# A change to a kernel

A Trainium2 kernel in Tile. Each change is traced through the code before it is run; then its result is given, and at the end why.

## The inputs

From the reference program:

~~~python
kernel_name = 'mk_recurrent_d2_jaxref_r8_9585d6'
~~~

The reference program's inputs, by name, type and shape:

~~~text
L0_attn_x: float32 [4, 512, 128]
L0_attn_Wq: float32 [128, 1024]
L0_attn_Wk: float32 [128, 1024]
L0_attn_Wv: float32 [128, 1024]
L0_attn_Wo: float32 [1024, 128]
L0_attn_betas: float32 [1, 16, 1, 64]
L0_attn_memory0: float32 [1, 16, 64, 64]
L0_attn_z0: float32 [1, 16, 1, 64]
L0_ffn_Wr: float32 [128, 8]
L0_ffn_Wg: float32 [8, 128, 64]
L0_ffn_Wu: float32 [8, 128, 64]
L0_ffn_Wd: float32 [8, 64, 128]
L0_ffn_Sg: float32 [128, 128]
L0_ffn_Su: float32 [128, 128]
L0_ffn_Sd: float32 [128, 128]
L0_ffn_expert_bias: float32 [8]
L1_attn_Wq: float32 [128, 128]
L1_attn_bq: float32 [128]
L1_attn_Wk: float32 [128, 128]
L1_attn_bk: float32 [128]
L1_attn_Wv: float32 [128, 128]
L1_attn_bv: float32 [128]
L1_attn_Wo: float32 [128, 128]
L1_attn_bo: float32 [128]
L1_attn_phase_modulators: float32 [16, 16]
L1_attn_interference_weights: float32 [16]
L1_ffn_wg1: float32 [128, 32]
L1_ffn_bg1: float32 [32]
L1_ffn_wg2: float32 [32, 8]
L1_ffn_w_in: float32 [8, 128, 256]
L1_ffn_w_out: float32 [8, 256, 128]
~~~

## The kernel

This version passes the check below. Parts that the changes do not touch are left out, as marked.

~~~python
import math
from contextlib import ExitStack
import numpy as np
import concourse.bass as bass
import concourse.tile as tile
from concourse import bass_isa, mybir
from concourse.masks import make_identity
from concourse._compat import with_exitstack
F32 = mybir.dt.float32
I32 = mybir.dt.int32
BF16 = mybir.dt.bfloat16
U32 = mybir.dt.uint32
AF = mybir.ActivationFunctionType
ALU = mybir.AluOpType
AX = mybir.AxisListType
PSUM = bass.MemoryType.PSUM
P = 128
B, S, D = 4, 512, 128
NT = 16
EPS = 1e-5
H0, DK, LSEG = 16, 64, 64
NEG = -1e30
SUM_MIN, SUM_MAX = 1e-25, 1e30
CUT = 600.0
NE, F0 = 8, 64
HF, G1 = 256, 32
H1, D1, WL = 16, 8, 16
WC = 8
KERR = 2.7e-18 * 1000000.0
SCALE1 = 1.0 / math.sqrt(D1)
COS_IS_ONE = 2.0**-13
A = 0.325
LIMIT = 0.65
NF = 3
POLY = 6
STRIP = 50
ROWS1 = 65
MEET = (((0, 0), (0, 1), (1, 0), (1, 1)), ((0, 2), (2, 0), (1, 2), (2, 1)))
MAGIC = 1.5 * 2.0**23
TWO_PI = 6.283185
def channel_weights():
    s = LIMIT * np.cos((np.arange(161) + 0.5) * np.pi / 161)
    a = (1 - np.cos((np.arange(81) + 0.5) * np.pi / 81)) / 2
    parts = [np.exp(f * A * s) for f in (1, 2, 3)] + [s * s, s, np.ones_like(s)]
    c = np.linalg.lstsq(np.stack(parts, 1), np.exp(np.outer(s, a)), rcond=1e-15)[0]
    return np.polynomial.chebyshev.chebfit(2 * a - 1, c.T, POLY).T
def bc(ap, axis, n):
    shape = list(ap.shape)
    return ap.unsqueeze(axis).to_broadcast(shape[:axis] + [n] + shape[axis:])
class Kernel:
    def __init__(self, ctx, tc, ins, out):
        self.ctx, self.tc, self.nc, self.i, self.out = ctx, tc, tc.nc, ins, out
    def tiles_of(self, x, n):
        b, g, p = n // 4, (n // 2) % 2, n % 2
        return x[b].rearrange("(g q p t) d -> g p q t d", g=2, q=32, p=2, t=4)[g, p]
    def load_first(self, pool, pool_attn):
# ... lines 57 to 60 left out
        self.wr = pool.tile([P, NE], F32, name="wr")
        nc.gpsimd.dma_start(out=self.wr, in_=i["L0_ffn_Wr"])
        self.ebias = pool.tile([P, NE], F32, name="ebias")
        nc.gpsimd.dma_start(out=self.ebias, in_=i["L0_ffn_expert_bias"].partition_broadcast(P))
        self.sg = pool.tile([P, 128], F32, name="sg")
        nc.gpsimd.dma_start(out=self.sg, in_=i["L0_ffn_Sg"])
        self.su = pool.tile([P, 128], F32, name="su")
        nc.gpsimd.dma_start(out=self.su, in_=i["L0_ffn_Su"])
        self.sd = pool.tile([P, D], F32, name="sd")
        nc.gpsimd.dma_start(out=self.sd, in_=i["L0_ffn_Sd"])
        self.wg = pool.tile([P, NE, F0], F32, name="wg")
        nc.sync.dma_start(out=self.wg, in_=i["L0_ffn_Wg"].rearrange("e d f -> d e f"))
        self.wu = pool.tile([P, NE, F0], F32, name="wu")
        nc.sync.dma_start(out=self.wu, in_=i["L0_ffn_Wu"].rearrange("e d f -> d e f"))
        self.wd = pool.tile([P, NE // 2, D], F32, name="wd")
# ... lines 76 to 79 left out
        for w in ("Wq", "Wk", "Wv"):
            t = pool_attn.tile([P, H0 * DK], F32, name=f"l0{w}")
            nc.sync.dma_start(out=t, in_=i[f"L0_attn_{w}"])
            self.wqkv.append(t)
        self.wo = pool_attn.tile([P, H0, D], F32, name="l0wo")
# ... lines 85 to 89 left out
        be = i["L0_attn_betas"][0, :, 0].rearrange("(hp a p) v -> a p hp v", a=2, p=2)
        self.gate = pool_attn.tile([P, 4, 2, DK], F32, name="gate")
# ... lines 92 to 97 left out
    def load_memory(self, pool):
# ... lines 99 to 102 left out
        for k in range(3):
            t = pool.tile([P, 4, 2, 2, DK + 1], F32, name=f"mz{k}")
# ... lines 105 to 111 left out
        self.cap = pool.tile([P, 2, LSEG], F32, name="cap")
# ... lines 113 to 120 left out
    def load_memory_any(self, pool):
        nc, i = self.nc, self.i
        self.mz0 = pool.tile([P, 4, 2, DK + 1], F32, name="mz0")
# ... lines 124 to 130 left out
        self.mask = pool.tile([P, LSEG], F32, name="mask")
# ... lines 132 to 138 left out
    def load_second_any(self, pool, keep):
        nc, i = self.nc, self.i
        for w in ("q", "k"):
            t = pool.tile([P, 4, 4, 32], F32, name=f"l1w{w}")
# ... lines 143 to 146 left out
            bt = pool.tile([P, 4], F32, name=f"l1b{w}")
# ... lines 148 to 152 left out
        self.wv = pool.tile([P, D], F32, name="l1wv")
        nc.sync.dma_start(out=self.wv, in_=i["L1_attn_Wv"])
        self.bv = pool.tile([P, D], F32, name="l1bv")
        nc.gpsimd.dma_start(out=self.bv, in_=i["L1_attn_bv"].partition_broadcast(P))
        self.w1["o"] = keep.tile([P, D], F32, name="l1wo")
        nc.sync.dma_start(out=self.w1["o"], in_=i["L1_attn_Wo"])
    def load_second(self, pool):
        nc, i = self.nc, self.i
        self.w1, self.b1, self.wt, self.bt = {}, {}, {}, {}
        for w in ("q", "k", "v"):
            self.w1[w] = pool.tile([P, D], F32, name=f"l1w{w}")
            nc.sync.dma_start(out=self.w1[w], in_=i[f"L1_attn_W{w}"])
            flat = pool.tile([P, D], F32, name=f"l1b{w}f")
            nc.gpsimd.dma_start(out=flat, in_=i[f"L1_attn_b{w}"].partition_broadcast(P))
            self.wt[w] = pool.tile([P, D], F32, name=f"l1w{w}t")
            self.bt[w] = pool.tile([P, D], F32, name=f"l1b{w}t")
# ... lines 169 to 173 left out
            if w != "v":
                self.b1[w] = pool.tile([P, 1], F32, name=f"l1b{w}")
                nc.gpsimd.dma_start(out=self.b1[w], in_=i[f"L1_attn_b{w}"].unsqueeze(1))
        self.b1["o"] = pool.tile([P, D], F32, name="l1bo")
        nc.gpsimd.dma_start(out=self.b1["o"], in_=i["L1_attn_bo"].partition_broadcast(P))
        self.pm = pool.tile([P, WL, H1], F32, name="pm")
# ... lines 180 to 182 left out
        self.iw = pool.tile([P, WL], F32, name="iw")
# ... lines 184 to 186 left out
        self.pm_hw = pool.tile([P, 2], F32, name="pm_hw")
        self.iw_hw = pool.tile([P, 1], F32, name="iw_hw")
        phases = i["L1_attn_phase_modulators"].rearrange("w (q m o) -> o q w m", o=2, q=4)
        self.wo_rep = pool.tile([P, 4, D], F32, name="wo_rep")
# ... lines 191 to 202 left out
    def load_experts(self, pool):
        nc, i = self.nc, self.i
        self.wg1 = pool.tile([P, G1], F32, name="wg1")
        nc.gpsimd.dma_start(out=self.wg1, in_=i["L1_ffn_wg1"])
        self.bg1 = pool.tile([G1, 1], F32, name="bg1")
        nc.gpsimd.dma_start(out=self.bg1, in_=i["L1_ffn_bg1"].unsqueeze(1))
        self.wg2 = pool.tile([G1, NE], F32, name="wg2")
        nc.gpsimd.dma_start(out=self.wg2, in_=i["L1_ffn_wg2"])
        self.w_in = pool.tile([P, NE, HF], F32, name="w_in")
        nc.sync.dma_start(out=self.w_in, in_=i["L1_ffn_w_in"].rearrange("e d h -> d e h"))
        self.w_out = pool.tile([P, NE, 2, D], F32, name="w_out")
# ... lines 214 to 217 left out
    def layernorm(self, pool, psum, layer):
        nc = self.nc
        mv = pool.tile([P, NT, 2], F32, name=f"mv{layer}")
        for n in range(NT):
            st = pool.tile([P, 6], F32, name=f"st{layer}_{n}", tag="st", bufs=3)
            nc.vector.bn_stats(st, self.x[:, n, :])
            nc.vector.bn_aggr(mv[:, n, :], st)
        rstd = pool.tile([P, NT], F32, name=f"rstd{layer}")
        nc.scalar.activation(rstd, mv[:, :, 1], AF.Sqrt, bias=self.eps)
        nc.vector.reciprocal(rstd, rstd)
        xnT = self.top.tile([P, NT, P], F32, name=f"xnT{layer}", tag="xnT")
        for b in range(B):
            pt = psum.tile([P, 4, P], F32, name=f"lnt{layer}_{b}", tag="t", bufs=2)
            for k in range(4):
                n = b * 4 + k
                xn = pool.tile([P, D], F32, name=f"xn{layer}_{n}", tag="xn", bufs=4)
# ... lines 234 to 240 left out
    def top_two(self, pool, vals, layer):
        nc = self.nc
        top = pool.tile([P, NT, 8], F32, name=f"top{layer}")
        idx = pool.tile([P, NT, 8], U32, name=f"idx{layer}")
# ... lines 245 to 247 left out
        idf = pool.tile([P, NT, 2], F32, name=f"idf{layer}")
        nc.vector.tensor_copy(idf, idx[:, :, 0:2])
        at = []
        for k in range(2):
            m = pool.tile([P, NT, NE], F32, name=f"at{layer}_{k}")
# ... lines 253 to 257 left out
    def pin(self, ins):
        return self.tc.keep_in_program_order(ins)
    def mm1(self, *args, **kw):
        return self.pin(self.nc.tensor.matmul(*args, **kw))
    def act1(self, *args, **kw):
        return self.pin(self.nc.scalar.activation(*args, **kw))
    def vec1(self, ins):
        return self.pin(ins)
    def ffn0(self, xnT):
        nc, tc = self.nc, self.tc
        g0 = self.top.tile([P, NT, D], F32, name="g0", tag="g")
        with tc.tile_pool(name="f0", bufs=1) as pool, tc.tile_pool(
            name="f0p", bufs=1, space=PSUM
        ) as psum:
            lp = psum.tile([P, NT, NE], F32, name="lp0", tag="sh")
# ... lines 273 to 276 left out
            lg = pool.tile([P, NT, NE], F32, name="lg0")
            nc.vector.tensor_tensor(lg, lp, bc(self.ebias, 1, NT), ALU.add)
            top, at = self.top_two(pool, lg, 0)
            ex = pool.tile([P, NT], F32, name="ex")
            nc.vector.tensor_tensor(ex, top[:, :, 1], top[:, :, 0], ALU.subtract)
            nc.scalar.activation(ex, ex, AF.Exp)
            p1 = pool.tile([P, NT], F32, name="p1")
            nc.vector.tensor_scalar_add(p1, ex, 1.0)
            nc.vector.reciprocal(p1, p1)
            p2 = pool.tile([P, NT], F32, name="p2")
            nc.vector.tensor_mul(p2, ex, p1)
            rw = pool.tile([P, NT, NE], F32, name="rw")
# ... lines 289 to 291 left out
            for b in range(B):
                toks = xnT[:, b * 4 : b * 4 + 4, :]
                def glu(w_gate, w_up, name):
                    pg = psum.tile([P, 4, P], F32, name=f"pg{name}", tag="pg", bufs=2)
                    pu = psum.tile([P, 4, P], F32, name=f"pu{name}", tag="pu", bufs=2)
                    nc.tensor.matmul(pg, lhsT=w_gate, rhs=toks, start=True, stop=True)
                    nc.tensor.matmul(pu, lhsT=w_up, rhs=toks, start=True, stop=True)
                    h = pool.tile([P, 4, P], F32, name=f"h{name}", tag="h", bufs=3)
                    nc.scalar.activation(h, pg, AF.Silu)
                    nc.vector.tensor_mul(h, h, pu)
                    return h
                acc = pool.tile([P, 4, D], F32, name=f"acc0_{b}", tag="acc", bufs=2)
                h = glu(self.sg, self.su, f"s{b}")
                sh = psum.tile([P, 4, D], F32, name=f"sh{b}", tag="sh")
# ... lines 306 to 310 left out
                for j in range(NE // 2):
# ... lines 312 to 316 left out
                    for r in range(2):
                        e, half = 2 * j + r, slice(r * 64, r * 64 + 64)
                        eo = psum.tile([P, 4, D], F32, name=f"eo{b}_{e}", tag=f"eo{r}")
# ... lines 320 to 332 left out
    def attn0(self, xnT, g0):
        nc, tc = self.nc, self.tc
        halves = [slice(0, 64), slice(64, 128)]
        self.sums0 = self.late.tile([P, 2, 2, 4], F32, name="sums0")
        nc.vector.memset(self.sums0, 1.0)
        with tc.tile_pool(name="a0", bufs=2) as pool, tc.tile_pool(
            name="a0p", bufs=1, space=PSUM
        ) as psum:
            nc.scalar.activation(self.gate, self.gate, AF.Sigmoid)
            gate2 = pool.tile([P, 4, 2, DK], F32, name="gate2", bufs=1)
            nc.vector.tensor_scalar(gate2, self.gate, -1.0, 1.0, ALU.mult, ALU.add)
            vone = []
            for k in range(3):
                t = pool.tile([P, 4, 2, DK + 1], F32, name=f"vone{k}", bufs=1)
# ... lines 347 to 349 left out
            def wide(name):
                return psum.tile([P, 2, S], F32, name=name, tag="w", bufs=3)
            def narrow(name):
                return psum.tile([P, S], F32, name=name, tag="t", bufs=2)
            def project(h):
                if h >= 2 * B:
                    return []
                qkv[h] = dst = [
                    pool.tile([P, 32, 64], F32, name=f"pj{h}_{wi}", tag=f"pj{wi}")
# ... lines 359 to 377 left out
            def blocks(n, w):
                s = n % 4
                return qkv[n // 4][w][:, s * 8 : s * 8 + 8, :]
            def scores(n):
# ... lines 382 to 391 left out
                e = pool.tile([P, 2, 4, P], F32, name=f"E{n}", tag="E")
# ... lines 393 to 399 left out
            def last(n):
                return n % 8 == 7
            def elu_exp(n, w):
                t = pool.tile([P, 8, 64], F32, name=f"elu{w}{n}", tag=f"elu{w}")
                self.vec1(nc.vector.tensor_scalar_min(t, blocks(n, w), 0.0))
                self.act1(t, t, AF.Exp)
                seg[n][w] = t
            def elu(n, w):
                t = seg[n][w]
                self.vec1(nc.vector.scalar_tensor_tensor(
                    t, blocks(n, w), 0.0, t, ALU.max, ALU.add
                ))
            def key_sums(n):
                z = pool.tile([P, 8], F32, name=f"zs{n}", tag="zs")
                self.vec1(nc.vector.tensor_reduce(z, seg[n][1], AX.X, ALU.add))
                seg[n]["z"] = z
            def turn(n, src, name):
                ps = narrow(f"{name}{n}").rearrange("p (hp c) -> p hp c", hp=4)
                for hp in range(4):
                    self.pin(nc.tensor.transpose(
                        ps[:, hp], src[:, 2 * hp : 2 * hp + 2, :].rearrange("d a j -> d (a j)"),
                        self.ident,
                    ))
                return ps.rearrange("p hp (x d) -> p hp x d", x=2)
            def keys(n):
                t = pool.tile([P, 4, 2, DK], F32, name=f"sk{n}", tag="sk")
                self.act1(t, turn(n, seg[n][1], "pk"), AF.Copy)
                seg[n]["sk"] = t
            def values(n):
                t = vone[n % 3]
                self.act1(t[:, :, :, 0:DK], turn(n, blocks(n, 2), "pv"), AF.Copy)
            def heads(ps):
                return ps[:, :, 0 : 4 * (DK + 1)].rearrange("p x (y v) -> p x y v", v=DK + 1)
            def over(t):
                return t.rearrange("p (x hp) y d -> p x (hp y) d", x=2)
            def divided(ps, t, r, sums):
                self.vec1(nc.vector.reciprocal(r, sums))
                self.vec1(nc.vector.tensor_tensor(
                    over(t), heads(ps)[:, :, :, 0:DK], bc(r, 3, DK), ALU.mult
                ))
            def memory(n):
# ... lines 441 to 450 left out
                t = seg[n]["t1"] = pool.tile([P, 4, 2, DK], F32, name=f"t1{n}", tag="t1")
                r = pool.tile([P, 2, 4], F32, name=f"rm{n}", tag="rm")
# ... lines 453 to 479 left out
            def attend(n):
# ... lines 481 to 489 left out
                sums = pool.tile([P, 2, 4], F32, name=f"rd{n}", tag="rd")
# ... lines 491 to 495 left out
                t = pool.tile([P, 4, 2, DK], F32, name=f"t2{n}", tag="t2")
# ... lines 497 to 500 left out
            def attended(n):
                if n % 4 == 0:
                    attT[n // 4] = pool.tile([P, 4, 4, P], F32, name=f"attT{n}", tag="attT")
                ps = narrow(f"pa{n}").rearrange("p (hp c) -> p hp c", hp=4)
                for hp in range(4):
                    self.pin(nc.tensor.transpose(
                        ps[:, hp, :], seg[n]["att"][:, hp].rearrange("i p v -> i (p v)"),
                        self.ident,
                    ))
                self.act1(attT[n // 4][:, n % 4], ps, AF.Copy)
            def output(h):
# ... lines 512 to 520 left out
                sg = pool.tile([P, 2, D], F32, name=f"sg{h}", tag="sg")
# ... lines 522 to 569 left out
    def ffn1(self, xnT, between=()):
        nc, tc = self.nc, self.tc
        between = list(between)
        g1 = self.top.tile([P, NT, D], F32, name="g1", tag="g")
        with tc.tile_pool(name="f1", bufs=1) as pool, tc.tile_pool(
            name="f1p", bufs=1, space=PSUM
        ) as psum:
            lp = psum.tile([P, NT, NE], F32, name="lp1", tag="lp")
            for b in range(B):
                pg = psum.tile([P, 4, P], F32, name=f"pgr{b}", tag="ph", bufs=3)
# ... lines 580 to 583 left out
                gT = pool.tile([G1, 4, P], F32, name=f"gT{b}", tag="gT", bufs=2)
# ... lines 585 to 590 left out
            pb = pool.tile([P, NT, NE], F32, name="pb")
            sm = pool.tile([P, NT], F32, name="sm")
# ... lines 593 to 599 left out
            gw = pool.tile([P, NT, NE], F32, name="gw")
# ... lines 601 to 603 left out
            acc = pool.tile([P, NT, D], F32, name="acc1")
            done = None
            for b in range(B):
                toks = xnT[:, b * 4 : b * 4 + 4, :]
                for e in range(NE):
# ... lines 609 to 611 left out
                    h = pool.tile([P, 2, 4, P], F32, name=f"h1_{b}_{e}", tag="h", bufs=3)
                    for c in range(2):
                        ph = psum.tile([P, 4, P], F32, name=f"ph{b}_{e}_{c}", tag="ph", bufs=3)
# ... lines 615 to 619 left out
                    eo = psum.tile([P, 4, D], F32, name=f"eo1_{b}_{e}", tag="eo", bufs=3)
# ... lines 621 to 642 left out
    def cos_turns(self, out, turns, tmp):
        nc = self.nc
        nc.vector.tensor_scalar(tmp, turns, 0.25, MAGIC, ALU.add, ALU.add)
        nc.vector.scalar_tensor_tensor(tmp, tmp, MAGIC, turns, ALU.subtract, ALU.subtract)
        nc.scalar.activation(out, tmp, AF.Sin, bias=self.half_pi[: out.shape[0]], scale=-TWO_PI)
    def scales1(self, pool, keep):
        nc = self.nc
        nc.vector.tensor_scalar_mul(self.pm, self.pm, 1.0 / (2.0 * math.pi))
        tmp = pool.tile([P, WL, H1], F32, name="pmt")
        self.cos_turns(self.pm, self.pm, tmp)
        self.scl = keep.tile([P, H1, WL], F32, name="scl")
        nc.vector.scalar_tensor_tensor(
            self.scl.rearrange("p h w -> p w h"), self.pm, SCALE1, self.pm, ALU.mult, ALU.mult
        )
        nc.vector.tensor_scalar_mul(self.iw, self.iw, 1.0 / WL)
    def chebyshev(self, pool, a2, name):
        nc = self.nc
        rows, n = a2.shape
        t = pool.tile([rows, POLY + 1, n], F32, name=f"t{name}")
        nc.vector.memset(t[:, 0], 1.0)
        nc.vector.tensor_scalar_add(t[:, 1], a2, -1.0)
        for k in range(2, POLY + 1):
            nc.vector.scalar_tensor_tensor(
                t[:, k], t[:, 1], 2.0, t[:, k - 1], ALU.mult, ALU.mult
            )
            nc.vector.tensor_sub(t[:, k], t[:, k], t[:, k - 2])
        return t
    def mixing1(self, pool, keep):
        nc = self.nc
        w = channel_weights()
        self.to_den = keep.tile([P, 2, 4, 4, WL], F32, name="to_den")
        self.to_mix = keep.tile([P, 2, 2, 4, 32], F32, name="to_mix")
        nc.gpsimd.memset(self.to_mix, 0.0)
        self.diag = keep.tile([P, 4, 4], F32, name="diag")
        r = pool.tile([P, 1], F32, name="r")
# ... lines 678 to 682 left out
        of = {}
        for each in (32, WL, D1):
            m = pool.tile([P, 4], F32, name=f"of{each}")
            nc.gpsimd.memset(m, 1.0)
            for at in range(0, P, each * 4):
                part = m[at : at + each * 4]
                nc.gpsimd.affine_select(
                    out=part, in_=part, pattern=[[-each, 4]], compare_op=ALU.is_ge, fill=0.0,
                    base=0, channel_multiplier=1,
                )
                nc.gpsimd.affine_select(
                    out=part, in_=part, pattern=[[each, 4]], compare_op=ALU.is_ge, fill=0.0,
                    base=each - 1, channel_multiplier=-1,
                )
            of[each] = m
        self.count = keep.tile([P, 4, 4], F32, name="count")
        nc.gpsimd.memset(self.count, 0.0)
        nc.gpsimd.memset(self.count[64:65, 2], 1.0)
        nc.vector.tensor_scalar_mul(self.count[0:32, 1], of[D1][0:32], SCALE1)
        nc.vector.tensor_scalar_mul(self.count[32:64, 0], of[D1][32:64], SCALE1**2)
        for at in range(0, P, 32):
            rows = slice(at, at + 32)
            nc.vector.tensor_scalar_mul(
                self.count[rows, 3], of[D1][rows], SCALE1**2 * (1.0 if at == 96 else 2.0)
            )
        cw = pool.tile([P, 6, POLY + 1], F32, name="cw")
# ... lines 709 to 711 left out
        a2 = pool.tile([P, H1 * WL], F32, name="a2")
        nc.vector.tensor_scalar_mul(a2, self.scl.rearrange("p h w -> p (h w)"), 2.0 / SCALE1)
        t = self.chebyshev(pool, a2, "hw")
        for x in range(2):
            own = pool.tile([P, POLY + 1], F32, name=f"own{x}")
            for j in range(3):
                sel = pool.tile([P, 1], F32, name=f"sel{x}_{j}")
# ... lines 719 to 721 left out
                else:
                    nc.vector.scalar_tensor_tensor(
                        own, cw[:, 3 * x + j], sel, own, ALU.mult, ALU.add
                    )
            acc = pool.tile([P, H1 * WL], F32, name=f"acc_{x}")
            nc.vector.tensor_scalar_mul(acc, t[:, 0], own[:, 0:1])
            for k in range(1, POLY + 1):
                nc.vector.scalar_tensor_tensor(
                    acc, t[:, k], own[:, k : k + 1], acc, ALU.mult, ALU.add
                )
            nc.vector.tensor_tensor(
                self.to_den[:, x], acc.rearrange("p (q u w) -> p u q w", u=4, q=4),
                bc(bc(of[32], 1, 4), 3, WL), ALU.mult,
            )
        turns = pool.tile([P, 2], F32, name="turns")
        nc.vector.tensor_scalar_mul(turns, self.pm_hw, 1.0 / (2.0 * math.pi))
        tmp = pool.tile([P, 2], F32, name="turns_t")
        self.cos_turns(turns, turns, tmp)
        b2 = pool.tile([P, 2], F32, name="b2")
        nc.vector.scalar_tensor_tensor(b2, turns, 2.0, turns, ALU.mult, ALU.mult)
        t = self.chebyshev(pool, b2, "u")
        c = pool.tile([P, 6, 2], F32, name="c6")
        part = pool.tile([P, 6, 2], F32, name="c6p")
        for k in range(POLY + 1):
            nc.vector.tensor_tensor(
                part if k else c, bc(cw[:, :, k], 2, 2), bc(t[:, k], 1, 6), ALU.mult
            )
            if k:
                nc.vector.tensor_add(c, c, part)
        nc.vector.tensor_scalar(c, c, self.iw_hw, 1.0 / WL, ALU.mult, ALU.mult)
        for x in range(2):
            for j in range(3):
                ch = pool.tile([P, 2, 4], F32, name=f"ch{x}_{j}")
                nc.vector.tensor_tensor(
                    ch, bc(c[:, 3 * x + j], 2, 4), bc(of[WL], 1, 2), ALU.mult
                )
                nc.vector.tensor_copy(
                    self.to_mix[:, x, :, :, 9 * j : 9 * j + D1], bc(ch, 3, D1)
                )
    def begin1(self):
        nc, keep = self.nc, self.keep1
        self.bounds = keep.tile([P, 2 * B * H1 + 2], F32, name="bounds")
        self.feat = keep.tile([P, 16, ROWS1 + P], F32, name="feat")
        nc.gpsimd.memset(self.feat[:, :, ROWS1 - 1 : ROWS1], 1.0)
        self.sets1 = []
        for k in range(2):
            strip = keep.tile([P, 4, H1, STRIP], F32, name=f"strip{k}")
            nc.gpsimd.memset(strip, 0.0)
            nc.gpsimd.memset(strip[:, :, :, 26:27], 1.0)
            lin = keep.tile([P, 2, 4, 4, 32], F32, name=f"lin{k}")
            nc.gpsimd.memset(lin, 0.0)
            self.sets1.append((strip, lin))
        self.rows1 = keep.tile([P, 4, S], F32, name="rows1")
        nc.gpsimd.memset(self.rows1[64:65], 1.0)
        self.rows2 = keep.tile([P, 4, S], F32, name="rows2")
        self.now1, self.banks1, self.inv1, self.prod1 = {}, {}, {}, {}
    def prepare1(self, b, xnT):
        nc, pool, psum = self.nc, self.a1q, self.a1qp
        toks = xnT[:, b * 4 : b * 4 + 4, :]
        strip, lin = self.sets1[b % 2]
        norms = self.bounds[:, 0 : 2 * B * H1].rearrange("p (a b h) -> p a b h", a=2, b=B)
        now = self.now1[b] = {"strip": strip, "lin": lin}
        def tokens(w):
            def pe():
                ps = psum.tile([P, 4, D], F32, name=f"pt{w}{b}", tag="prep")
                for k in range(4):
                    self.mm1(
                        ps[:, k, :], lhsT=xnT[:, b * 4 + k, :], rhs=self.wt[w],
                        start=True, stop=True,
                    )
                return ps
            def rest(ps):
                if w == "v":
                    self.vec1(nc.vector.tensor_tensor(
                        strip[:, :, :, 18:26], ps.rearrange("p k (h d) -> p k h d", d=D1),
                        bc(self.bt[w].rearrange("p (h d) -> p h d", d=D1), 1, 4), ALU.add,
                    ))
                    return
                t = pool.tile([P, 4 * H1, D1], F32, name=f"tok{w}{b}", tag="tok")
                self.vec1(nc.vector.tensor_tensor(
                    t.rearrange("p (k h) d -> p k (h d)", k=4), ps, bc(self.bt[w], 1, 4), ALU.add
                ))
                sq = pool.tile([P, 4 * H1, D1], F32, name=f"tsq{w}{b}", tag="tsq")
                nc.gpsimd.tensor_mul(sq, t, t)
                size = pool.tile([P, 4, H1], F32, name=f"size{w}{b}", tag="size")
                self.vec1(nc.vector.tensor_reduce(
                    size.rearrange("p k h -> p (k h)"), sq, AX.X, ALU.add
                ))
                self.vec1(nc.vector.tensor_reduce(
                    norms[:, int(w == "k"), b], size.rearrange("p k h -> p h k"), AX.X, ALU.max
                ))
                if w == "q":
                    return
                fours = "p (g r) d -> p g (r d)"
                nc.gpsimd.tensor_copy(self.feat[:, :, 0:32], t.rearrange(fours, r=4))
                nc.gpsimd.tensor_copy(self.feat[:, :, 32:64], sq.rearrange(fours, r=4))
                twice = pool.tile([P, 4 * H1, 2 * D1], F32, name=f"twice{b}", tag="twice")
                for k in range(2):
                    nc.gpsimd.tensor_copy(twice[:, :, k * D1 : (k + 1) * D1], t)
                for d in range(1, 5):
                    at = ROWS1 + 32 * (d - 1)
                    nc.gpsimd.tensor_mul(
                        self.feat[:, :, at : at + 32].rearrange("p g (r d) -> p g r d", r=4),
                        t.rearrange("p (g r) d -> p g r d", r=4),
                        twice[:, :, d : d + D1].rearrange("p (g r) d -> p g r d", r=4),
                    )
            return pe, rest
        def project(w):
            def pe():
                ps = psum.tile([P, S], F32, name=f"pj{w}{b}", tag="prep")
                self.mm1(ps, lhsT=self.w1[w], rhs=toks, start=True, stop=True)
                return ps
            def rest(ps):
                t = pool.tile([P, S], F32, name=f"{w}T{b}", tag="qT")
                self.act1(t, ps, AF.Identity, bias=self.b1[w])
                if w == "q":
                    dram = now["dram"] = self.a1d.tile(
                        [H1, 2 * D1, S], F32, name=f"qd{b}", tag="qd"
                    )
                    for k in range(2):
                        nc.sync.dma_start(out=dram[:, k * D1 : (k + 1) * D1, :], in_=t)
                dram = now["parts" + w] = self.a1d.tile(
                    [H1, 2, 4, D1, S], BF16, name=f"{w}d{b}", tag=f"{w}d"
                )
                for k in range(3):
                    part = pool.tile([P, S], BF16, name=f"part{w}{b}_{k}", tag=f"part{k}")
                    self.vec1(nc.vector.tensor_copy(part, t))
                    if k < 2:
                        nc.gpsimd.tensor_sub(t, t, part)
                    for x in range(2):
                        for i, pair in enumerate(MEET[x]):
                            if pair[w == "k"] == k:
                                nc.sync.dma_start(out=dram[:, x, i], in_=part)
            return pe, rest
        def forms(m):
            def pe():
                ps = psum.tile([P, 2, 4, 9], F32, name=f"pl{b}_{m}", tag="prep")
                for x, (at, rows) in enumerate(((0, ROWS1), (ROWS1, P))):
                    for k in range(4):
                        self.mm1(
                            ps[:rows, x], lhsT=self.feat[:, k * 4 + m, at : at + rows],
                            rhs=strip[:, k, 4 * m : 4 * m + 4, 18:27],
                            start=(k == 0), stop=(k == 3),
                        )
                return ps
            def rest(ps):
                for slot in range(3):
                    self.vec1(nc.vector.tensor_tensor(
                        lin[:ROWS1, 0, m, :, 9 * slot : 9 * slot + 9], ps[:ROWS1, 0],
                        bc(self.count[:ROWS1, slot], 2, 9), ALU.mult,
                    ))
                self.vec1(nc.vector.tensor_tensor(
                    lin[:, 1, m, :, 0:9], ps[:, 1], bc(self.count[:, 3], 2, 9), ALU.mult
                ))
            return pe, rest
# ... lines 877 to 880 left out
    def operands1(self, b, m):
        nc, now = self.nc, self.now1[b]
        for w in ("q", "k"):
            src = now["parts" + w].rearrange("(r m) x i d s -> m x r (i d) s", m=4)[m]
            for x in range(2):
                t = self.a1q.tile([P, S], BF16, name=f"{w}{x}_{b}_{m}", tag=f"{w}{x}", bufs=3)
                nc.sync.dma_start(out=t, in_=src[x])
                now[w, x, m] = t
    def features1(self, b, m):
# ... lines 890 to 892 left out
        for k in range(2):
            nc.sync.dma_start(out=one[k * 32 : k * 32 + 32], in_=src[:, 0:D1])
        nc.gpsimd.tensor_mul(one[32:64], one[32:64], one[32:64])
        other = self.a1q.tile([P, S], F32, name=f"other{b}_{m}", tag="other", bufs=1)
        for d in range(1, 5):
            rows = slice(d * 32 - 32, d * 32)
            nc.sync.dma_start(out=two[rows], in_=src[:, d : d + D1])
            nc.sync.dma_start(out=other[rows], in_=src[:, 0:D1])
        nc.gpsimd.tensor_mul(two, two, other)
    def bank1(self, b, m):
        now, psum = self.now1[b], self.a1p
        def pe():
            ps = psum.tile([P, S], F32, name=f"b1_{b}_{m}", tag="mix", bufs=2)
            for x, (rows, t) in enumerate(((ROWS1, self.rows1), (P, self.rows2))):
                self.mm1(
                    ps, lhsT=now["lin"][:rows, x, m].rearrange("p r d -> p (r d)"),
                    rhs=t[:rows, m], start=(x == 0), stop=(x == 1),
                )
            return ps
        def rest(ps):
            t = self.a1.tile([P, S], F32, name=f"bank1_{b}_{m}", tag="bank1", bufs=3)
            self.act1(t, ps, AF.Copy)
            self.banks1[b, m, 1] = t
        return pe, rest
    def sums1(self, b, mm):
        psum = self.a1p
        def pe():
            ps = psum.tile([P, S], F32, name=f"den{b}_{mm}", tag="mix", bufs=2)
            for x in range(2):
                for o in range(2):
                    m = 2 * mm + o
                    self.mm1(
                        ps[o * 64 : o * 64 + 64],
                        lhsT=self.to_den[:, x, m].rearrange("p q w -> p (q w)"),
                        rhs=self.banks1[b, m, x], start=(x == 0), stop=(x == 1),
                    )
            return ps
        def rest(ps):
            t = self.a1.tile([P, S], F32, name=f"inv{b}_{mm}", tag="inv", bufs=1)
            self.vec1(self.nc.vector.reciprocal(t, ps))
            self.inv1[b, mm] = t
        return pe, rest
    def quotients1(self, b, mm, x):
        psum = self.a1p
        def pe():
            out = []
            for o in range(2):
                ps = psum.tile([P, S], F32, name=f"mix{b}_{mm}_{x}_{o}", tag="mix", bufs=2)
                rows = slice(o * 64, o * 64 + 64)
                self.mm1(
                    ps, lhsT=self.to_mix[rows, x, mm].rearrange("p q r -> p (q r)"),
                    rhs=self.inv1[b, mm][rows], start=True, stop=True,
                )
                out.append(ps)
            return out
        def rest(out):
            for o in range(2):
                m = 2 * mm + o
                t = self.a1.tile([P, S], F32, name=f"pr{b}_{m}_{x}", tag=f"pr{x}", bufs=4 - 2 * x)
                self.vec1(self.nc.vector.tensor_mul(t, self.banks1[b, m, x], out[o]))
                if x == 0:
                    self.prod1[b, m] = t
                else:
                    self.nc.gpsimd.tensor_add(self.prod1[b, m], self.prod1[b, m], t)
        return pe, rest
    def output1(self, b, g1):
        nc, psum = self.nc, self.a1p
        def pe():
            po = psum.tile([P, 4, D], F32, name=f"po1_{b}", tag="mix", bufs=2)
            for k in range(4):
                for m in range(4):
                    self.mm1(
                        po[:, k, :], lhsT=self.prod1[b, m][:, k * P : (k + 1) * P],
                        rhs=self.wo_rep[:, m], start=(m == 0), stop=(m == 3),
                    )
            return po
        def rest(po):
            y = self.a1.tile([P, 4, D], F32, name=f"y{b}", tag="pr1", bufs=2)
            self.vec1(nc.vector.tensor_tensor(y, po, bc(self.b1["o"], 1, 4), ALU.add))
            nc.gpsimd.tensor_mul(y, y, g1[:, b * 4 : b * 4 + 4, :])
            nc.gpsimd.tensor_add(y, y, self.x[:, b * 4 : b * 4 + 4, :])
            for k in range(4):
                nc.sync.dma_start(out=self.tiles_of(self.out, b * 4 + k), in_=y[:, k])
        return pe, rest
    def attn1(self, xnT, g1):
        nc, tc = self.nc, self.tc
        flag = self.late.tile([P, 1], I32, name="flag")
        with tc.tile_pool(name="a1", bufs=2) as self.a1, tc.tile_pool(
            name="a1p", bufs=1, space=PSUM
        ) as self.a1p:
            pool, psum = self.a1, self.a1p
            def scores(i):
                b, m, k = i // 16, i // 4 % 4, i % 4
                now = self.now1[b]
                out = [
                    psum.tile([P, 2, S], F32, name=f"s{i}_{pair}", tag="s", bufs=2)
# ... lines 989 to 999 left out
            def function(i, f, src):
                out = []
                for pair in range(2):
                    t = pool.tile([P, 2, S], F32, name=f"e{f}_{i}_{pair}", tag=f"e{f}", bufs=4)
                    if f == 0:
                        self.act1(t, src[pair], AF.Exp, scale=SCALE1 * A)
                    elif f == 1:
                        self.act1(t, src[pair], AF.Square)
                    else:
                        self.vec1(nc.vector.tensor_mul(t, src[0][pair], src[1][pair]))
                    out.append(t)
                return out
            def over_keys(i, f, ex):
                b, m, k = i // 16, i // 4 % 4, i % 4
                if k == 0 and f == 0:
                    self.acc = psum.tile([P, S], F32, name=f"acc{b}_{m}", tag="acc")
                at = 18 - 9 * f
                for r in range(4):
                    self.mm1(
                        self.acc[r * 32 : r * 32 + 32],
                        lhsT=self.now1[b]["strip"][:, k, m * 4 + r, at : at + 32],
                        rhs=ex[r // 2][:, r % 2],
                        start=(k == 0 and f == 0), stop=(k == 3 and f == 2),
                    )
            def bank0(i):
                t = pool.tile([P, S], F32, name=f"bank0_{i}", tag="bank0", bufs=3)
                self.vec1(nc.vector.tensor_copy(t, self.acc))
                self.banks1[(i - 4) // 16, (i - 4) // 4 % 4, 0] = t
            def mixing(b, t):
                if t in (1, 3, 5, 9) and b == 0:
                    return None
                return {
                    1: lambda: self.sums1(b - 1, 1), 3: lambda: self.quotients1(b - 1, 1, 0),
                    5: lambda: self.quotients1(b - 1, 1, 1), 9: lambda: self.output1(b - 1, g1),
                    7: lambda: self.bank1(b, 0), 8: lambda: self.bank1(b, 1),
                    10: lambda: self.sums1(b, 0), 12: lambda: self.quotients1(b, 0, 0),
                    13: lambda: self.bank1(b, 2), 14: lambda: self.quotients1(b, 0, 1),
                    15: lambda: self.bank1(b, 3),
                }.get(t, lambda: None)()
# ... lines 1039 to 1088 left out
            every = keep.tile([P, nb + 2], F32, name="every")
            nc.gpsimd.partition_all_reduce(every, bounds, P, bass_isa.ReduceOp.max)
            big = keep.tile([P, B * H1], F32, name="big")
            nc.vector.tensor_mul(big, every[:, 0 : B * H1], every[:, B * H1 : nb])
            most = keep.tile([P, 1], F32, name="most")
            nc.vector.tensor_reduce(most, big, AX.X, ALU.max)
            bad = keep.tile([P, 3], F32, name="bad")
# ... lines 1096 to 1103 left out
    def attn0_any(self, xnT, g0):
        nc, tc = self.nc, self.tc
        with tc.tile_pool(name="a0c", bufs=2) as pool, tc.tile_pool(
            name="a0cp", bufs=2, space=PSUM
        ) as psum:
            nc.scalar.activation(self.gate, self.gate, AF.Sigmoid)
            vone = []
            for k in range(3):
                t = pool.tile([P, 4, 2, DK + 1], F32, name=f"vone{k}", bufs=1)
# ... lines 1113 to 1115 left out
            for b in range(B):
                mz = self.mz0
                for g in range(2):
                    qT, kT, vT, sqT = self.project0_any(pool, psum, xnT, b, g)
                    attT = pool.tile([P, 4, 4, P], F32, name=f"attT{b}_{g}", tag="attT")
# ... lines 1121 to 1127 left out
                    for p in range(2):
                        n, half = b * 4 + g * 2 + p, slice(p * 64, p * 64 + 64)
                        po = psum.tile([P, D], F32, name=f"po{n}", tag="proj")
# ... lines 1131 to 1135 left out
                        sg = pool.tile([P, D], F32, name=f"sg{n}", tag="sg")
                        nc.vector.tensor_mul(sg, po, g0[:, n, :])
                        nc.vector.tensor_add(self.x[:, n, :], self.x[:, n, :], sg)
    def project0_any(self, pool, psum, xnT, b, g):
        nc = self.nc
        outs = []
        for wi, w in enumerate(self.wqkv):
            dst = pool.tile([P, 32, 64], F32, name=f"pj{b}_{g}_{wi}", tag=f"pj{wi}")
            view = dst.rearrange("d k (t c) -> d (k t) c", c=16)
            for cq in range(4):
                ps = psum.tile([P, 4, P], F32, name=f"pp{b}_{g}_{wi}_{cq}", tag="proj")
# ... lines 1147 to 1161 left out
        sq = pool.tile([P, 32, 64], F32, name=f"sq{b}_{g}", tag="sq")
# ... lines 1163 to 1166 left out
    def segment0_any(self, pool, psum, name, s, qT, kT, vT, sqT, attT, mz, vone, last):
        nc = self.nc
        halves = [slice(0, 64), slice(64, 128)]
        sc = psum.tile([P, 8, 64], F32, name=f"sc{name}", tag="sd")
# ... lines 1171 to 1176 left out
        pr = pool.tile([P, 8, 64], F32, name=f"pr{name}", tag="pr")
# ... lines 1178 to 1180 left out
        nmx = pool.tile([P, 8], F32, name=f"nmx{name}", tag="nmx")
# ... lines 1182 to 1184 left out
        den = pool.tile([P, 8], F32, name=f"den{name}", tag="den")
# ... lines 1186 to 1188 left out
        pk = psum.tile([P, 4, 2, 64], F32, name=f"pk{name}", tag="t")
# ... lines 1190 to 1195 left out
        if not last:
            sk = pool.tile([P, 4, 2, 64], F32, name=f"sk{name}", tag="sk")
# ... lines 1198 to 1200 left out
        pv = psum.tile([P, 4, 2, 64], F32, name=f"pv{name}", tag="t")
# ... lines 1202 to 1208 left out
        t2 = pool.tile([P, 4, 2, DK], F32, name=f"t2{name}", tag="t2")
        for p in range(2):
            mm = psum.tile([P, 4, DK + 1], F32, name=f"mm{name}_{p}", tag=f"m{p}", bufs=1)
# ... lines 1212 to 1217 left out
            rm = pool.tile([P, 4], F32, name=f"rm{name}_{p}", tag="rm")
            nc.vector.reciprocal(rm, mm[:, :, DK])
            nc.vector.tensor_mul(t2[:, :, p, :], mm[:, :, 0:DK], bc(rm, 2, DK))
        if not last:
            new = pool.tile([P, 4, 2, DK + 1], F32, name=f"mz{name}", tag="mz")
            for a in range(2):
                mu = psum.tile([P, 4, DK + 1], F32, name=f"mu{name}_{a}", tag=f"m{a}", bufs=1)
# ... lines 1225 to 1233 left out
        pp = psum.tile([P, 4, 2, 64], F32, name=f"pt{name}", tag="t")
# ... lines 1235 to 1240 left out
        prT = pool.tile([P, 4, 2, 64], F32, name=f"prT{name}", tag="prT")
        nc.scalar.copy(prT, pp)
        dot = psum.tile([P, 4, 2, DK], F32, name=f"dot{name}", tag="sd")
# ... lines 1244 to 1250 left out
        att = pool.tile([P, 4, 2, DK], F32, name=f"att{name}", tag="att")
# ... lines 1252 to 1254 left out
        pa = psum.tile([P, 4, P], F32, name=f"pa{name}", tag="t")
# ... lines 1256 to 1261 left out
    def project1_any(self, xnT, keep):
        nc, tc = self.nc, self.tc
        self.qk = {}
        with tc.tile_pool(name="p1", bufs=1) as pool, tc.tile_pool(
            name="p1p", bufs=1, space=PSUM
        ) as psum:
            for w in ("q", "k"):
                t = keep.tile([P, 4, NT, P], F32, name=f"l1{w}T")
                for u in range(4):
                    for b in range(B):
                        ps = psum.tile([P, 4, P], F32, name=f"pq{w}_{u}_{b}", tag="pq", bufs=4)
# ... lines 1273 to 1281 left out
            self.v = keep.tile([P, NT, D], F32, name="l1v")
            for b in range(B):
                ps = psum.tile([P, 4, D], F32, name=f"pv1_{b}", tag="pv", bufs=2)
# ... lines 1285 to 1292 left out
    def attn1_any(self, g1):
        nc, tc = self.nc, self.tc
        tag = "c"
        with tc.tile_pool(name=f"a1{tag}", bufs=2) as pool, tc.tile_pool(
            name=f"a1p{tag}", bufs=2, space=PSUM
        ) as psum:
            for b in range(B):
                for qt in range(4):
                    n = b * 4 + qt
                    comb = pool.tile([P, D], F32, name=f"comb{tag}{n}", tag="comb")
                    for h in range(H1):
                        self.head1(pool, psum, f"{tag}{n}_{h}", n, b, h, comb)
                    pc = psum.tile([P, P], F32, name=f"pc{tag}{n}", tag="o")
                    nc.tensor.transpose(pc, comb, self.ident)
                    cT = pool.tile([P, P], F32, name=f"cT{tag}{n}", tag="cT")
                    nc.vector.tensor_copy(cT, pc)
                    po = psum.tile([P, D], F32, name=f"po1{tag}{n}", tag="o")
                    nc.tensor.matmul(po, lhsT=cT, rhs=self.w1["o"], start=True, stop=True)
                    y = pool.tile([P, D], F32, name=f"y{tag}{n}", tag="y")
# ... lines 1312 to 1315 left out
    def head1(self, pool, psum, name, n, b, h, comb):
        nc = self.nc
        u, rows = h // 4, slice((h % 4) * 32, (h % 4) * 32 + D1)
        ps = psum.tile([P, S], F32, name=f"s{name}", tag="s")
# ... lines 1320 to 1323 left out
        acc = pool.tile([P, S], F32, name=f"acc{name}", tag="acc")
        for w0 in range(0, WL, WC):
            part = f"{name}_{w0}"
            ex = pool.tile([P, WC, S], F32, name=f"ex{part}", tag="ex", bufs=3)
            den = pool.tile([P, WC], F32, name=f"den{part}", tag="den")
            scl = self.scl[:, h, w0 : w0 + WC]
            nc.vector.tensor_tensor(ex, bc(ps, 1, WC), bc(scl, 2, S), ALU.mult)
            tu = pool.tile([P, WC, S], F32, name=f"tu{part}", tag="tu", bufs=1)
            tm = pool.tile([P, WC, S], F32, name=f"tm{part}", tag="tm", bufs=1)
# ... lines 1333 to 1337 left out
            nmx = pool.tile([P, WC], F32, name=f"nmx{part}", tag="nmxc")
# ... lines 1339 to 1353 left out
        pt = psum.tile([P, 4, P], F32, name=f"pt{name}", tag="pt")
        for k in range(4):
            nc.tensor.transpose(pt[:, k, :], acc[:, k * P : (k + 1) * P], self.ident)
        aT = pool.tile([P, 4, P], F32, name=f"aT{name}", tag="aT")
        nc.scalar.copy(aT, pt)
        pav = psum.tile([P, D1], F32, name=f"pav{name}", tag="o")
# ... lines 1360 to 1366 left out
    def run(self):
        nc, tc, ctx = self.nc, self.tc, self.ctx
        self.top = ctx.enter_context(tc.tile_pool(name="top", bufs=1))
        self.eps = self.top.tile([P, 1], F32, name="eps")
        nc.vector.memset(self.eps, EPS)
        self.half_pi = self.top.tile([P, 1], F32, name="half_pi")
        nc.vector.memset(self.half_pi, math.pi / 2.0)
        self.ident = self.top.tile([P, P], F32, name="ident")
        make_identity(nc, self.ident)
        self.iota = self.top.tile([P, NE], F32, name="iota")
# ... lines 1377 to 1380 left out
        self.x = self.top.tile([P, NT, D], F32, name="x")
        late = self.late = ctx.enter_context(tc.tile_pool(name="late", bufs=1))
        with tc.tile_pool(name="wf1", bufs=1) as wf1:
            with tc.tile_pool(name="w0", bufs=1) as w0:
                with tc.tile_pool(name="wf0", bufs=1) as wf0:
# ... lines 1386 to 1389 left out
                    with tc.tile_pool(name="ln0", bufs=1) as pool, tc.tile_pool(
# ... lines 1391 to 1393 left out
                    with tc.tile_pool(name="mx", bufs=1) as mx:
# ... lines 1395 to 1398 left out
            with tc.tile_pool(name="ln1", bufs=1) as pool, tc.tile_pool(
# ... lines 1400 to 1403 left out
            keep, prep, prepp, dram = (
                tc.tile_pool(name="a1k", bufs=1, side="right"),
                tc.tile_pool(name="a1q", bufs=1, side="right"),
                tc.tile_pool(name="a1qp", bufs=1, space=PSUM, side="right"),
                tc.tile_pool(name="a1d", bufs=2, space=bass.MemoryType.DRAM),
# ... lines 1409 to 1423 left out
    def run_any(self):
        tc = self.tc
        with tc.tile_pool(name="wf1c", bufs=1) as wf1:
            self.load_experts(wf1)
            with tc.tile_pool(name="w0c", bufs=1) as w0:
                self.load_first(w0, w0)
                self.load_memory_any(w0)
                with tc.tile_pool(name="ln2", bufs=1) as pool, tc.tile_pool(
# ... lines 1432 to 1436 left out
            with tc.tile_pool(name="ln3", bufs=1) as pool, tc.tile_pool(
# ... lines 1438 to 1441 left out
        with tc.tile_pool(name="keep", bufs=1) as keep:
            with tc.tile_pool(name="l2c", bufs=1) as pool:
# ... lines 1444 to 1447 left out
def kernel_body(ctx: ExitStack, tc: tile.TileContext, ins: dict, out: bass.AP):
    Kernel(ctx, tc, ins, out).run()
_OUTS = [((4, 512, 128), "float32")]
def kernel(**inputs):
# ... lines 1452 to 1456 left out
    for name in inputs:
        a = _np.ascontiguousarray(inputs[name])
        arrays[f"in_{name}_dram"] = a
        args[name] = nc.dram_tensor(
# ... lines 1461 to 1463 left out
    out = nc.dram_tensor(
# ... lines 1465 to 1471 left out
~~~

## The check

Each version is built for the chip and then run in the instruction-level simulator with its race detector on. The run must end, and the outputs must be finite and agree with the reference within bounds. A version can fail by a data race, a semaphore race, a deadlock, NaN or inf, wrong values, a read of memory that it has not written, or a refusal by the build. The simulator fills memory that was never written with NaN and refuses most reads of bytes that still belong to an earlier tile. Tile gives a tile its slot at its first write; tiles of one tag take their slots in the order in which the code first writes them, while other ready work may be reordered; a deadlock over slots is found when the kernel is built.

## Change 1, to the kernel above

~~~diff
--- before.py
+++ after.py
@@ -797,9 +797,12 @@
                         bc(self.bt[w].rearrange("p (h d) -> p h d", d=D1), 1, 4), ALU.add,
                     ))
                     return
-                t = pool.tile([P, 4 * H1, D1], F32, name=f"tok{w}{b}", tag="tok")
+                twice = pool.tile([P, 4 * H1, 2 * D1], F32, name=f"tok{w}{b}", tag="tok")
+                t = twice[:, :, 0:D1]
                 self.vec1(nc.vector.tensor_tensor(
-                    t.rearrange("p (k h) d -> p k (h d)", k=4), ps, bc(self.bt[w], 1, 4), ALU.add
+                    t.rearrange("p (k h) d -> p k h d", k=4),
+                    ps.rearrange("p k (h d) -> p k h d", d=D1),
+                    bc(self.bt[w].rearrange("p (h d) -> p h d", d=D1), 1, 4), ALU.add,
                 ))
                 sq = pool.tile([P, 4 * H1, D1], F32, name=f"tsq{w}{b}", tag="tsq")
                 nc.gpsimd.tensor_mul(sq, t, t)
@@ -812,12 +815,15 @@
                 ))
                 if w == "q":
                     return
-                fours = "p (g r) d -> p g (r d)"
-                nc.gpsimd.tensor_copy(self.feat[:, :, 0:32], t.rearrange(fours, r=4))
-                nc.gpsimd.tensor_copy(self.feat[:, :, 32:64], sq.rearrange(fours, r=4))
-                twice = pool.tile([P, 4 * H1, 2 * D1], F32, name=f"twice{b}", tag="twice")
-                for k in range(2):
-                    nc.gpsimd.tensor_copy(twice[:, :, k * D1 : (k + 1) * D1], t)
+                fours = "p (g r) d -> p g r d"
+                nc.gpsimd.tensor_copy(
+                    self.feat[:, :, 0:32].rearrange("p g (r d) -> p g r d", r=4),
+                    t.rearrange(fours, r=4),
+                )
+                nc.gpsimd.tensor_copy(
+                    self.feat[:, :, 32:64], sq.rearrange("p (g r) d -> p g (r d)", r=4)
+                )
+                nc.gpsimd.tensor_copy(twice[:, :, D1 : 2 * D1], t)
                 for d in range(1, 5):
                     at = ROWS1 + 32 * (d - 1)
                     nc.gpsimd.tensor_mul(
@@ -845,9 +851,11 @@
                 )
                 for k in range(3):
                     part = pool.tile([P, S], BF16, name=f"part{w}{b}_{k}", tag=f"part{k}")
-                    self.vec1(nc.vector.tensor_copy(part, t))
+                    nc.gpsimd.tensor_copy(part, t)
                     if k < 2:
-                        nc.gpsimd.tensor_sub(t, t, part)
+                        left = pool.tile([P, S], F32, name=f"left{w}{b}_{k}", tag="left")
+                        nc.gpsimd.tensor_sub(left, t, part)
+                        t = left
                     for x in range(2):
                         for i, pair in enumerate(MEET[x]):
                             if pair[w == "k"] == k:
~~~

### Trace

1. The diff, hunk by hunk.
 - Hunk 1 (`tokens.rest`): the tile of tag `tok` grows from `[P, 64, 8]` to `[P, 64, 16]` F32. `t` becomes the view `twice[:, :, 0:D1]`. The VectorE add uses 4-D views of `t`, `ps` (tag `prep`, PSUM) and `self.bt[w]`.
 - Hunk 2: the copies into `self.feat[:, :, 0:32]` and `[32:64]` get new views. The separate tile of tag `twice` goes, and a single GpSimd copy fills `twice[:, :, 8:16]`.
 - Hunk 3 (`project.rest`): the `part` copy moves from a pinned VectorE instruction to GpSimd without a pin. The residual is written to a new tile `left`, tag `left`, `[P, S]` F32, instead of in place, and `t` is rebound to it.

2. Hunk 1, shapes. `t` is `[128, 64, 8]` with a step of 16 elements between groups. `t.rearrange("p (k h) d -> p k h d", k=4)` only splits a dimension, giving `[128, 4, 16, 8]`. `ps` is `[128, 4, 128]`, and splitting its last axis with `d=8` gives `[128, 4, 16, 8]`. `self.bt[w]` split is `[128, 16, 8]`, and `bc(..., 1, 4)` inserts a 4, giving `[128, 4, 16, 8]`. All three agree. Could merging `(h d)` have failed on the strided view? The new code no longer merges there, which closes that. One input is in PSUM and one in SBUF, within the one-PSUM-input limit for VectorE that the Trainium skill states under PSUM.

3. Hunk 1, readers of `t`. `nc.gpsimd.tensor_mul(sq, t, t)` reads `[128, 64, 8]` strided and writes a dense `sq` of the same shape. The reductions read `sq` and `size`, not `t`. With `w == "q"` columns 8 to 15 of the tile stay unwritten. Is anything there read? `if w == "q": return` comes before every read of `twice`, and `t` covers columns 0 to 7 only.

4. Hunk 2, values. `t.rearrange("p (g r) d -> p g r d", r=4)` is `[128, 16, 4, 8]`. The destination `feat[:, :, 0:32]` split as `(r d)` with `r=4` has the same shape, so element (g, r, d) lands at column 8r+d, as before. `sq` is dense, so merging `(r d)` is legal there.

5. Hunk 2, the doubled half. `nc.gpsimd.tensor_copy(twice[:, :, D1 : 2 * D1], t)` reads columns 0 to 7 and writes 8 to 15: no overlap inside the instruction. The products read `twice[:, :, d : d + D1]`; d=1 reads 1 to 8, d=4 reads 4 to 11. Columns 0 to 7 come from the VectorE add, 8 to 11 from this copy, both on the same Tile tile and so tracked by access. No instruction rewrites `t` in between, so the values equal the old double copy.

6. Hunk 2, slots of `tok`. Order of first writes is `tokq`, `tokk` or the reverse for each batch: the lines that decide it are left out. Does any instruction that first-writes one of the two read the other? The add reads only `ps` and `self.bt[w]`, so `tokq0` is released after its `tensor_mul` and `tokk0` after its last product, and the slot passes on.

7. Space. Per partition, `tok` goes from 64·8·4 = 2048 to 4096 bytes, tag `twice` gives back 64·16·4 = 4096, and `left` adds 512·4 = 2048 for one slot. The net change is 2048 − 4096 + 2048 = 0 bytes, so the total is unchanged with one slot per tag.

8. Hunk 3, the moved copy. `nc.gpsimd.tensor_copy(part, t)` has both operands in SBUF: `t` comes from `self.act1(t, ps, AF.Identity, ...)` into a pool tile, and `part` is a BF16 pool tile. GpSimd never touches PSUM here. The neighbouring `tensor_sub` on GpSimd reads `part` partition by partition. Dropping the pin leaves the dependency through `part`, which Tile tracks; the DMAs of `part` depend on the same write.

9. Hunk 3, slots of `left`. Pool and count: `nc, pool, psum = self.nc, self.a1q, self.a1qp`; the pool is created by `tc.tile_pool(name="a1q", bufs=1, side="right")`, and `pool.tile([P, S], F32, name=f"left{w}{b}_{k}", tag="left")` passes no `bufs`. So the tag has one slot. (The line that binds `self.a1q` is left out; the pool's name is the tie, and `a1d` and `a1qp` match the same way.)

10. Hunk 3, the loop by hand for the first `project(w)`, b = 0.
 - k=0: `part0` is copied from the `qT` tile. `left_0` is first written by `tensor_sub(left, t, part)`, which reads the `qT` tile. It takes the single slot. Then `t = left_0`.
 - k=1: `part1` is copied from `left_0`. A new tile `left_1` is made. Its first write is `tensor_sub(left_1, left_0, part1)`.
 - k=2: `part2` would be copied from `left_1`; no subtraction.

11. Can `left_1` get a slot at k=1? Tile gives the slot at the first write, so the subtraction cannot be placed until the slot of `left_0` is free. The release of `left_0` depends on all its accessors, and these are the k=0 subtraction, the k=1 copy, and the k=1 subtraction itself, as its input `t`. The subtraction therefore waits for a release that waits for that same subtraction. Reordering of other ready work does not help: the cycle has one instruction and one release. No branch skips it, since `if k < 2` holds for k=0 and k=1.

12. Was the earlier form subject to the same? `nc.gpsimd.tensor_sub(t, t, part)` wrote in place in the `qT` tile, so no second tile was needed while the first was read. The rebinding `t = left` is what makes the new tile need the old one.

13. Other tags in the loop: `part0`, `part1`, `part2` are separate tags, each released after its DMAs and its subtraction, with no self-wait. The `qT` tile is released after `part0`, the k=0 subtraction and, for q, its two DMAs.

14. Weighing. Hunks 1 and 2 hold in shape, value and write coverage, and the space is neutral. The chain over tag `left` in a one-slot pool needs two live tiles in one instruction, on every schedule and already in the first projection. The forecast is a deadlock over slots, found when the kernel is built, before any value is computed.

Verdict before the run: it deadlocks (chance of passing: 4 in 100).

### Result

The version deadlocked.

~~~text
DeadlockException: Deadlock detected!
Tile leftk0_1_5371 (needed by I-5372, InstTensorTensor from kernel.py::857) is waiting for a slot of tag 'left' of pool 'a1q' (bufs=1); all of that tag's slots are held by leftk0_0_5364.
Tile k0_0_3_6457 (needed by I-6458, InstDMACopy from kernel.py::895) is waiting for a slot of tag 'k0' of pool 'a1q' (bufs=3); all of that tag's slots are held by k0_0_0_6068, k0_0_1_6076, k0_0_2_6246.
If the tiles on a line above must be live at the same time, raise bufs= for their tag or give some of them another tag.
  line 1475, in kernel: with tile.TileContext(nc) as tc:
~~~

## Trying a fix

Step 11 found this fault. `leftk0_1_5371` waits, for `I-5372`, on the only slot of `left`, held by its input `leftk0_0_5364`. The `k0` line likely follows from it: the missing third key part stalls the scores. The repair needs one residual tile, which keeps the pool's total.

~~~diff
--- before.py
+++ after.py
@@ -850,9 +850,9 @@
                     [H1, 2, 4, D1, S], BF16, name=f"{w}d{b}", tag=f"{w}d"
                 )
+                left = pool.tile([P, S], F32, name=f"left{w}{b}", tag="left")
                 for k in range(3):
                     part = pool.tile([P, S], BF16, name=f"part{w}{b}_{k}", tag=f"part{k}")
                     nc.gpsimd.tensor_copy(part, t)
                     if k < 2:
-                        left = pool.tile([P, S], F32, name=f"left{w}{b}_{k}", tag="left")
                         nc.gpsimd.tensor_sub(left, t, part)
                         t = left
~~~

Each projection now has one `left` tile: k=0 writes it from the `qT` tile, k=1 updates it in place, as the kernel did before, and k=2 only copies it. The next projection's first write waits for that last copy, which needs nothing later. The pool stays at step 7's net change of zero bytes. What remains is a fault hidden by the build, such as the unpinned GpSimd copies meeting the pinned order; that seems unlikely. Chance of passing: 88 in 100.

The patched version passed the check.

The run confirms that one residual tile per projection builds and passes in the simulator; the patched version was not run on a chip. The patch cures the fault. It gives up the separate tile for the second residual, so the k=1 subtraction is in place again, as in the kernel above. Two slots for `left` would be another place to mend, at 2048 bytes more per partition. The link to the `k0` line was a guess, marked likely, since `scores` is partly left out. No run tested a hunk alone.

## Why change 1 failed

Tile gives a tile its slot at its first write, and a tile's release depends on all its accessors. An instruction that first-writes a tile and reads an earlier one of the same tag therefore needs two slots. The check states that the slot is given at the first write; the message shows the slot still held by the input. Before the change, the in-place `nc.gpsimd.tensor_sub(t, t, part)` protected these lines, since it needed no second tile.

On a chip. The build stops while the instructions are being ordered, so no program exists and nothing reaches a chip.

The trace in hindsight. The forecast was right. Steps 9 to 11 decided it, and they hold. Step 9's reliance on the unprinted binding of `self.a1q` is settled by "pool 'a1q' (bufs=1)". Step 6 rests on left-out lines for "Order of first writes is `tokq`, `tokk`"; the message does not settle it. Step 10's "first `project(w)`" leaves `w` open; the message names `k`, batch 0. Step 7 recounted: 2048 − 4096 + 2048 = 0 bytes holds, and the patched version keeps that total. The views and values of steps 2 to 5 fit its pass, since it keeps those lines. Step 13 is wrong in one detail that does not bear on the verdict: `part2` has DMAs but no subtraction, as step 10 says. Step 1 is also wrong in a detail without weight: only the copy into `self.feat[:, :, 0:32]` gets new views, while the copy into `[32:64]` keeps its old ones with the pattern written out.

To carry over. When an instruction first-writes a tile, as when an in-place update in a loop becomes a fresh tile per trip that is rebound as the next trip's input, count the tiles of that tag that the instruction reads and first-writes, and compare with the tag's `bufs`.
